# A change to a kernel

A Trainium2 kernel in raw Bass. Each change is traced through the code before it is run; then its result is given, and at the end why.

## The inputs

From the reference program:

~~~python
kernel_name = 'mk_perceiver_d2_seqx_r4_42bd12'
~~~

The reference program's inputs, by name, type and shape:

~~~text
x: float32 [1, 128, 256]
ctx_1024: float32 [1, 12544, 256]
mask_SxS_bc0: bool [128, 128]
L0_xattn_Wq: float32 [256, 256]
L0_xattn_Wk: float32 [256, 256]
L0_xattn_Wv: float32 [256, 256]
L0_xattn_hist_W: float32 [256, 512]
L0_xattn_hist_b: float32 [512]
L0_xattn_hist_ln_g: float32 [512]
L0_xattn_hist_ln_b: float32 [512]
L0_xattn_ctx_W1: float32 [512, 128]
L0_xattn_ctx_b1: float32 [128]
L0_xattn_ctx_W2: float32 [128, 1]
L0_xattn_ctx_b2: float32 [1]
L0_xattn_kg_W1: float32 [512, 256]
L0_xattn_kg_b1: float32 [256]
L0_xattn_kg_ln_g: float32 [256]
L0_xattn_kg_ln_b: float32 [256]
L0_xattn_kg_W2: float32 [256, 144]
L0_xattn_kg_b2: float32 [144]
L0_xattn_proj_W: float32 [256, 256]
L0_xattn_proj_b: float32 [256]
L0_attn_Wh: float32 [256, 256]
L0_attn_bh: float32 [256]
L0_attn_Wq: float32 [256, 256]
L0_attn_bq: float32 [256]
L0_attn_Wk: float32 [256, 256]
L0_attn_bk: float32 [256]
L0_attn_Wv: float32 [256, 256]
L0_attn_bv: float32 [256]
L0_attn_beta: float32 [256]
L0_attn_ln_w: float32 [256]
L0_attn_ln_b: float32 [256]
L0_attn_Wo: float32 [256, 256]
L0_attn_bo: float32 [256]
L0_ffn_Wg: float32 [16, 256]
L0_ffn_We_gate: float32 [16, 128, 256]
L0_ffn_We_up: float32 [16, 128, 256]
L0_ffn_We_down: float32 [16, 256, 128]
L0_ffn_Ws_gate: float32 [512, 256]
L0_ffn_Ws_up: float32 [512, 256]
L0_ffn_Ws_down: float32 [256, 512]
L0_ffn_Wsg: float32 [1, 256]
L1_xattn_Wq: float32 [256, 256]
L1_xattn_bq: float32 [256]
L1_xattn_Wo: float32 [256, 256]
L1_xattn_bo: float32 [256]
L1_attn_w_qkvff: float32 [1280, 256]
L1_attn_w_gated: float32 [256, 256]
L1_attn_b_gated: float32 [256]
L1_attn_w_proj: float32 [256, 256]
L1_attn_b_proj: float32 [256]
L1_attn_gn_w: float32 [256]
L1_attn_gn_b: float32 [256]
L1_attn_w_ff: float32 [256, 512]
L1_attn_rms_w: float32 [256]
L1_ffn_U1: float32 [256, 64]
L1_ffn_V1: float32 [64, 1024]
L1_ffn_b1: float32 [1024]
L1_ffn_U2: float32 [1024, 64]
L1_ffn_V2: float32 [64, 256]
L1_ffn_b2: float32 [256]
~~~

## The kernel

This version passes the check below. Parts that the changes do not touch are left out, as marked.

~~~python
from contextlib import ExitStack
import numpy as np
import concourse.bass as bass
from concourse import mybir
F32 = mybir.dt.float32
F32R = mybir.dt.float32r
U8 = mybir.dt.uint8
U32 = mybir.dt.uint32
ALU = mybir.AluOpType
ACT = mybir.ActivationFunctionType
AX_X = mybir.AxisListType.X
P = 128
T = 128
D = 256
KD = D // P
H = 16
HD = D // H
S = 12544
# ... lines 19 to 21 left out
CH = 256
NCH = S // CH
HB = CH // 2
PW = 2 * CH
NP = -(-NCH // 2)
GC = 8
GP = GC // 2
GW = GC * CH
GROUPS = [(8 * g, 8 * g + 8) for g in range(5)] + [(40, 44), (44, 48), (48, 49)]
NGR = len(GROUPS)
STEADY = 5
FRONT_SLOT = 12
C2 = 512
CT = C2 // P
SUM_AT, MAX_COL, N_STAT = 2 * CT, 2 * CT + 1, 2 * CT + 2
DVE_HEADS = 12
TAPS = (3, 4, 5, 0, 1, 2, 6, 7, 8)
ROW_TOKENS = D // HD
# ... lines 40 to 61 stand in the diff
FH = 1024
class Steps:
    def __init__(self, sem, names):
        self.sem, self.names, self.at = sem, names.split(), 0
    def done(self, ins, name):
        assert self.names[self.at] == name, (self.names[self.at], name)
        self.at += 1
        ins.then_inc(self.sem, 1)
    def wait(self, eng, name):
        eng.wait_ge(self.sem, self.names.index(name) + 1)
def wait_at(eng, sem, value):
    if isinstance(value, int) and value <= 0:
        return
    eng.wait_ge(sem, value)
class Ring:
    def __init__(self, banks):
        self.banks, self.count = banks, 0
    def take(self):
        n = self.count
        self.count += 1
# ... lines 82 to 99 stand in the diff
    for name, width in parts:
        out[name] = (at, width)
        at += width
    return out, at
PE_STEPS = """
bias_mean xn1_t qkv0 kg1 scores0_0 scores0_1 scores0_2 scores0_3 kg_t kg2 shift_down0 shift_down1 shift_down2
shift_down3 shift_up0 shift_up1 shift_up2 shift_up3 prob_t0 prob_t1 prob_t2 prob_t3 pv0 o0_t proj0 xn2_t qkvh1
kv1 num_den gated1_t proj1 xn3_t gates expand0 expand1 contract0 expand2 contract1 expand3 contract2 expand4
# ... lines 108 to 127 stand in the diff
    ("x_q", KD * D), ("x_k", KD * D), ("x_v", KD * D), ("x_proj", KD * D), ("kg1", CT * D), ("kg2", KD * H * 9),
    ("a_kvh", KD * 3 * D), ("a_q", KD * D), ("a_o", KD * D), ("gates", KD * (E + 1)), ("a_bq", KD),
    ("kg_g", D), ("kg_b", D), ("beta", D), ("ln_w", D), ("ln_b", D)])
# ... lines 131 to 137 left out
FFN_PIECE = N_FFN // FFN_PIECES
# ... lines 139 to 145 left out
def constants():
    out = np.zeros((P, N_CONST), np.float32)
    def put(name, values):
        at, width = CONST_COLS[name]
        out[:, at:at + width] = values
# ... lines 151 to 155 left out
    high, low = np.zeros((2, P, 4, P), np.float32)
    for q in range(4):
        for hh in range(2):
            for d in range(HD):
# ... lines 160 to 170 stand in the diff
    half = D // 2
    scale_vec = (np.arange(0, D, 2, dtype=f) + f(0.4 * D)) / f(1.4 * D)
    power = np.arange(-T // 2, T - T // 2, dtype=f) / f(128)
# ... lines 174 to 182 left out
    ahead = np.arange(T)[None, :] - np.arange(T)[:, None]
# ... lines 184 to 186 left out
def build_kernel(nc, k_scratch, v_scratch, ones_scratch, ctx_t, x_in, mask_in, const_in, hist_in, l0_in, rows0_in, xw_in, x_bo_in, x_o_in, l1_in, rows1_in, v_in,
                 tables_in, out):
    with ExitStack() as outer:
        def sem(name):
            return outer.enter_context(nc.semaphore(name))
        def sb(name, shape, dt=F32, scope=outer):
            return scope.enter_context(nc.sbuf_tensor(name, shape, dt))
        bank = outer.enter_context(nc.psum_tensor("bank", [P, 8, 512], F32))
        const = sb("const", [P, N_CONST])
# ... lines 196 to 206 left out
        def part(tile, cols, name, k=None):
            at, width = cols[name]
            view = tile[:, at:at + width]
            return view if k is None else view.rearrange("p (k n) -> p k n", k=k)
        ident = part(const, CONST_COLS, "ident")
        same_head = part(const, CONST_COLS, "same_head")
        head_col = same_head.rearrange("p (h d) -> p h d", d=HD)[:, :, 0]
        iota = part(const, CONST_COLS, "iota")
        ab = ExitStack()
# ... lines 216 to 221 stand in the diff
        g_max = sb("g_max", [P, 1], scope=ab)
        g_w = sb("g_w", [P, NGR], scope=ab)
        la = ExitStack()
# ... lines 225 to 255 left out
        raw.close()
        vst = sb("vst", [P, 2, H, VT, VW], scope=la)
        la.close()
# ... lines 259 to 264 stand in the diff
        att = sb("att", [P, 3, H, T + 2], scope=lb)
# ... lines 266 to 276 stand in the diff
        kern = sb("kern", [P, H, 9], scope=lb)
        kern_m = sb("kern_m", [P, H], scope=lb)
        s_max = sb("s_max", [P, H], scope=lb)
        s_sum = sb("s_sum", [P, H], scope=lb)
# ... lines 281 to 308 left out
        ab.close()
        le = ExitStack()
        q_f = sb("q_f", [P, KD, T], scope=le)
# ... lines 312 to 326 stand in the diff
        k_stack0 = sb("k_stack0", [P, S], F32R, scope=lg)
        k_stack = (k_stack0, k_stack1)
        lg.close()
# ... lines 330 to 367 left out
        dve_s = Steps(sem("dve_steps"), DVE_STEPS)
        act_s = Steps(sem("act_steps"), ACT_STEPS)
# ... lines 370 to 373 left out
        h_bc, h_rw, h_nm, h_eh = sem("h_bc"), sem("h_rw"), sem("h_nm"), sem("h_eh")
        h_w1, h_hid, h_w2, h_lg = sem("h_w1"), sem("h_hid"), sem("h_w2"), sem("h_lg")
# ... lines 376 to 380 left out
        def pairs_of(group):
            lo, hi = GROUPS[group]
            return range(lo // 2, -(-hi // 2))
        def pieces_of(group):
            lo, hi = GROUPS[group]
            at, width = lo % GC * CH, (hi - lo) * CH
            return [(part, c, at + part * GW // 2, min(GW // 2, width - part * GW // 2))
                    for part in range(-(-width // (GW // 2))) for c in range(CT)]
        def pieces_before(n):
            return sum(len(pieces_of(g)) for g, (lo, hi) in enumerate(GROUPS) if hi <= n)
        def w1_bank(i):
            return {NP - 2: 2, NP - 1: 3}.get(i, 5)
        PIECES = sum(len(pieces_of(g)) for g in range(NGR))
        c_kp, c_kf, c_kh, c_kl = sem("c_kp"), sem("c_kf"), sem("c_kh"), sem("c_kl")
        c_vt, c_vc = sem("c_vt"), sem("c_vc")
        k_stored = [sem("k_stored0"), sem("k_stored1")]
        v_stored = [sem("v_stored0"), sem("v_stored1")]
        c_stack = [[sem(f"c_stack{b}{c}") for c in range(CHUNKS)] for b in range(2)]
        c_vals = [sem("c_vals0"), sem("c_vals1")]
        c_max, c_red, c_hm, c_nt = sem("c_max"), sem("c_red"), sem("c_hm"), sem("c_nt")
        c_sc, c_exp, c_wt = sem("c_sc"), sem("c_exp"), sem("c_wt")
        c_ev, c_ot, c_fill, ld_rows0 = sem("c_ev"), sem("c_ot"), [sem("c_fill0"), sem("c_fill1")], sem("ld_rows0")
        c_ones = sem("c_ones")
# ... lines 404 to 410 stand in the diff
                turn_at[s] = exp_ring.take()
        block = outer.enter_context(nc.Block())
        @block.sync
        def _(sp):
            sp.dma_start(const[:, :], const_in).then_inc(ld_const, 16)
            sp.dma_start(hw_W[:, :], hist_in[:, 0:KD * C2]).then_inc(ld_hist, 16)
            sp.dma_start(hw[:, :], hist_in[:, KD * C2:]).then_inc(ld_hist, 16)
            hist_src = ctx_t.rearrange("(k p) s -> p k s", p=P)
            def load_chunk(n):
                wait_at(sp, h_low, n - 1)
                sp.dma_start(hc_raw[:, n % 2], hist_src[:, :, n * CH:(n + 1) * CH]).then_inc(h_loaded[n % 2], 16)
            k_out = k_scratch.rearrange("w (m p) s -> w p m s", p=P)
            def store_keys(n):
                sp.wait_ge(c_kl, n + 1)
                cols = slice(n * CH, (n + 1) * CH)
                sp.dma_start(k_out[0, :, :, cols], k_high[:, n % 2].bitcast(F32)).then_inc(k_stored[n % 2], 16)
                sp.dma_start(k_out[1, :, :, cols], k_low[:, n % 2].bitcast(F32)).then_inc(k_stored[n % 2], 16)
            def store_values(g):
                sp.wait_ge(c_vc, min(VT // 2 * (g + 1), NCH))
# ... lines 430 to 432 left out
            for n in range(NCH + 8):
                if n < NCH:
                    load_chunk(n)
                if n == 1:
                    sp.dma_start(x_wts[:, :], xw_in).then_inc(ld_xw, 16)
# ... lines 438 to 441 left out
                if n == 7:
                    sp.dma_start(x[:, :], x_in).then_inc(ld_small, 16)
                    sp.dma_start(mask_bytes[:, :], mask_in).then_inc(ld_mask, 16)
                    pool_s.wait(sp, "v_ones")
                    sp.dma_start(ones_scratch.rearrange("a (p k) -> (a p) k", k=TILES), ones_tile[:, :]).then_inc(c_ones, 16)
                if n % 6 == 5 and n // 6 - 1 in range(L0_PIECES):
                    lo = (n // 6 - 1) * L0_PIECE
                    hi = min(lo + L0_PIECE, N_L0)
                    sp.dma_start(w0[:, lo:hi], l0_in[:, lo:hi]).then_inc(ld_l0, 16)
            store_values(VG - 1)
            dve_s.wait(sp, "history_done")
            sp.dma_start(rows0[:, :], rows0_in).then_inc(ld_rows0, 16)
            for n in range(FFN_PIECES):
                lo = n * FFN_PIECE
                sp.dma_start(wf[:, lo:lo + FFN_PIECE],
                             l0_in[:, N_L0 + lo:N_L0 + lo + FFN_PIECE]).then_inc(ld_ffn, 16)
# ... lines 458 to 482 stand in the diff
            for c in range(CHUNKS):
                load_keys(0, c)
            dve_s.wait(sp, "x3")
# ... lines 486 to 494 left out
            sp.wait_ge(c_sc, exp_at[EU * (NG - 1) - 1][0] + 1)
            sp.dma_start(x_o[:, :, :], x_o_in.rearrange("(k d) n -> d k n", d=HD)).then_inc(ld_xo, 16)
            sp.dma_start(x_bo[:, :], x_bo_in).then_inc(ld_xo, 16)
            sp.dma_start(w1[:, :], l1_in).then_inc(ld_l1, 16)
            sp.dma_start(rows1[:, :], rows1_in).then_inc(ld_l1, 16)
            sp.dma_start(v_w[:, :], v_in).then_inc(ld_l1, 16)
            sp.dma_start(tab[:, :], tables_in).then_inc(ld_l1, 16)
            dve_s.wait(sp, "x6")
            sp.dma_start(out, x[:, :]).then_inc(stored, 16)
            sp.wait_ge(stored, 16)
        @block.tensor
        def _(pe):
# ... lines 507 to 510 left out
            dve_s.wait(pe, "hist_constants")
            pe.wait_ge(ld_hist, 32)
            pe_s.done(product(bank[:, 4, 0:CT], [(inv_width[:, :], v_hist["b"])]), "bias_mean")
            dve_s.wait(pe, "hist_weights")
            def project(n, half):
# ... lines 516 to 518 left out
                wait_at(pe, h_nm, CT * (n - 2) + 2 * half + 2)
                for c in (2 * half, 2 * half + 1):
                    cols = slice(c * P, (c + 1) * P)
# ... lines 522 to 533 left out
            def spread_rstd(n):
                pe.wait_ge(h_rs, n + 1)
                wait_at(pe, h_rw, n)
                for s in range(2):
                    last = nc.tensor.matmul(bank[:, 4, s * HB:(s + 1) * HB], h_rstd[:, s:s + 1].broadcast_to([P, P]),
                                            ident, start=True, stop=True)
                last.then_inc(h_bc, 1)
            def weight_hidden(i, part_of):
                gb, at, width = i // GP % 2, i % GP * PW, pair_width(i)
                pe.wait_ge(h_eh, CT * i + 2 * part_of + 2)
                if part_of == 0:
                    wait_at(pe, h_hid, i)
                for c in (2 * part_of, 2 * part_of + 1):
                    last = nc.tensor.matmul(bank[:, w1_bank(i), 0:width], w1_hist[:, c, :], eh[:, gb, c, at:at + width],
                                            start=(c == 0), stop=(c == CT - 1))
                if part_of == 1:
                    last.then_inc(h_w1, 1)
            def weight_logit(i):
                width = pair_width(i)
                pe.wait_ge(h_hid, i + 1)
# ... lines 554 to 556 left out
            def keys_product(n):
                b = n % 2
                wait_at(pe, c_vc, n)
                for m in range(KD):
                    cols = slice(m * P, (m + 1) * P)
# ... lines 562 to 565 left out
            def values_turn(n):
                pe.wait_ge(c_kf, n + 1)
                for t in range(2):
                    for m in range(KD):
                        last = nc.tensor.transpose(bank[:, 7, t * D + m * P:t * D + (m + 1) * P],
                                                   k_full[:, n % 2, m, t * P:(t + 1) * P], ident)
                last.then_inc(c_vt, 1)
            dve_s.wait(pe, "x_parts")
            for n in range(NCH):
# ... lines 575 to 581 left out
                if n % 2 == 1 and 0 <= (n - 7) // 2:
                    weight_logit((n - 7) // 2)
                if 0 <= (n - 5) // 2:
# ... lines 585 to 601 stand in the diff
                    last = nc.tensor.transpose(bank[:, at, k * P:(k + 1) * P], src[:, k * P:(k + 1) * P], ident)
                pe_s.done(last, name_out)
            def bias(rows, cols, name, lo=0, width=None):
                at, n = cols[name]
                width = n if width is None else width
                return (ones_row[0:1, :], rows[0:1, at + lo:at + lo + width])
            pe.wait_ge(ld_l0, 16 * L0_PIECES)
            pe.wait_ge(h_nm, CT * NCH)
            turn("xn1", xn, "xn1_t")
            act_s.wait(pe, "xT1")
# ... lines 612 to 617 left out
            dve_s.wait(pe, "cc_wide")
# ... lines 619 to 621 left out
            dve_s.wait(pe, "q_blocks0")
            act_s.wait(pe, "kT0")
# ... lines 624 to 628 left out
            act_s.wait(pe, "kg_h")
# ... lines 630 to 635 left out
            act_s.wait(pe, "v0")
            for n, name in ((0, "shift_down"), (1, "shift_up")):
                for b in range(4):
                    dve_s.wait(pe, f"att0_{b}")
                    if n == 1:
                        act_s.wait(pe, f"down0_{b}")
# ... lines 642 to 644 left out
            for h in range(H):
                if h % 4 == 0:
                    act_s.wait(pe, f"prob0_{h // 4}")
# ... lines 648 to 732 left out
            dve_s.wait(pe, "q4_parts")
            for q in range(4):
                last = product(bank[:, 6 + q // 2, (q % 2) * 2 * T:(q % 2 + 1) * 2 * T],
# ... lines 736 to 763 stand in the diff
                n, at = exp_at[e]
# ... lines 765 to 775 stand in the diff
                pe.wait_ge(c_exp, exp_at[e][0] + 1)
# ... lines 777 to 801 stand in the diff
                        break
                    weigh(e)
                    done_now.append(e)
# ... lines 805 to 815 stand in the diff
            last.then_inc(c_ot, 1)
            dve_s.wait(pe, "o1")
            for h in range(H):
                last = nc.tensor.transpose(bank[0:HD, h // 4, (h % 4) * T:(h % 4 + 1) * T], o1[:, h * HD:(h + 1) * HD],
# ... lines 820 to 848 left out
            for h in range(H):
                if h == 0:
                    act_s.wait(pe, "ffT")
# ... lines 852 to 876 left out
            act_s.wait(pe, "hT")
# ... lines 878 to 881 left out
        def _(act):
            own = [0]
            def link(ins):
                own[0] += 1
                ins.then_inc(act_own, 1)
                act.wait_ge(act_own, own[0])
# ... lines 888 to 909 left out
            def squares(n, half):
# ... lines 911 to 913 left out
                for c in (2 * half, 2 * half + 1):
                    ins = A(square[:, c, :], bank[:, 2 * (n % 2) + half, (c % 2) * CH:(c % 2 + 1) * CH], ACT.Square,
                            bias=b_centered[:, c:c + 1])
                ins.then_inc(h_sq, 1)
            def widen(n):
                act.wait_ge(h_bc, n + 1)
                wait_at(act, h_nm, CT * n)
                A(rstd_wide[:, :], bank[:, 4, 0:CH], ACT.Copy).then_inc(h_rw, 1)
            def weights(group):
                lo, hi = GROUPS[group]
                gb, cols = lo // GC % 2, slice(lo % GC * CH, (lo % GC + hi - lo) * CH)
                act.wait_ge(h_gm, group + 1)
                A(logits[:, gb, cols], logits[:, gb, cols], ACT.Exp,
                  bias=group_stats[:, group, MAX_COL:MAX_COL + 1],
                  accum_out=group_stats[:, group, SUM_AT:SUM_AT + 1]).then_inc(h_p, 1)
            def keys_full(n):
                act.wait_ge(c_kp, n + 1)
                wait_at(act, c_vt, n - 1)
                wait_at(act, c_kl, n - 1)
                for m in range(KD):
                    ins = A(k_full[:, n % 2, m, :], bank[:, 7, m * CH:(m + 1) * CH], ACT.Identity, bias=xb[:, m:m + 1])
                ins.then_inc(c_kf, 1)
            def values_copy(n):
                group, at = divmod(2 * n, VT)
                act.wait_ge(c_vt, n + 1)
                if at == 0:
                    wait_at(act, v_stored[group % 2], 16 * (group // 2))
                if n == 0:
                    pool_s.wait(act, "v_ones")
                A(vst[:, group % 2, :, at:at + 2, 0:HD].rearrange("p h t d -> p t h d"),
                  bank[:, 7, :].rearrange("p (t h d) -> p t h d", t=2, h=H), ACT.Copy).then_inc(c_vc, 1)
            high_part(0)
            high_part(1)
            def group_before(n):
                group = (n - GC - 7) // GC
# ... lines 949 to 972 left out
            widen(NCH - 1)
            hide_act(NP - 4)
            feature_pair(NCH)
            feature_pair(NCH + 1)
# ... lines 977 to 995 stand in the diff
            dve_s.wait(act, "kern_shift")
            act_s.done(A(kern[:, :, :], kern[:, :, :], ACT.Exp), "kern_e")
            for n, name in ((0, "shift_down"), (1, "shift_up")):
# ... lines 999 to 1004 left out
            for h in range(H):
                if h == DVE_HEADS:
                    dve_s.wait(act, "s_max_rest")
                ins = A(conv[:, h, :], conv[:, h, :], ACT.Exp, bias=s_max[:, h:h + 1], accum_out=s_sum[:, h:h + 1])
# ... lines 1009 to 1019 left out
            for r in range(E // ER + 1):
# ... lines 1021 to 1023 left out
                act_s.done(A(silu[:, r % 2], bank[:, 2 + 2 * (r % 2), :].rearrange("p (n t) -> p n t", t=T), ACT.Silu),
                           f"silu{r}")
            def maxima_row(s):
                n, at = turn_at[s]
# ... lines 1028 to 1047 stand in the diff
                    sums_copy(ready)
                    ready = None
                for s in turns:
# ... lines 1051 to 1062 left out
            for c in range(FH // P):
                ins = A(hT[:, c, :], bank[:, 2 + c // 4, (c % 4) * T:(c % 4 + 1) * T], ACT.Gelu_apprx_tanh,
# ... lines 1065 to 1067 left out
        def _(pool):
# ... lines 1069 to 1074 left out
            dve_s.wait(pool, "hist_weights")
            nc.gpsimd.memset(vst[:, :, :, :, HD:VW], 1.0).then_inc(pool_own, 1)
# ... lines 1077 to 1081 left out
            def deviation(n):
                pool.wait_ge(h_ve, n + 1)
                wait_at(pool, h_bc, n)
                TT(h_rstd[:, :], h_var[:, :], half_power[:, 0:1].broadcast_to([P, 2]), ALU.pow).then_inc(h_rs, 1)
# ... lines 1086 to 1099 left out
            def link(ins):
                passed[0] += 1
                ins.then_inc(pool_own, 1)
                pool.wait_ge(pool_own, passed[0])
            rest = H - DVE_HEADS
            theirs = conv[:, DVE_HEADS:H, :]
            for tap in TAPS:
                if tap == 0:
                    act_s.wait(pool, "down0_3")
                if tap == 6:
                    act_s.wait(pool, "up0_3")
                src = att[:, tap // 3, DVE_HEADS:H, tap % 3:tap % 3 + T]
# ... lines 1112 to 1126 left out
        def _(dve):
            V = nc.vector
            own = [0]
            def link(ins):
                own[0] += 1
                ins.then_inc(dve_own, 1)
                dve.wait_ge(dve_own, own[0])
            def done(ins, name):
                dve_s.done(ins, name)
                dve_s.wait(dve, name)
# ... lines 1137 to 1155 left out
            done(V.tensor_tensor(x_low[:, :, :], xw, x_high[:, :, :].bitcast(F32), ALU.subtract), "x_parts")
# ... lines 1157 to 1183 left out
            def logit(i):
                group, at, width = group_of(i), i % GP * PW, pair_width(i)
# ... lines 1186 to 1192 left out
                if i == pairs_of(group)[-1]:
                    dve.wait_ge(h_lg, i + 1)
                    V.tensor_reduce(group_stats[:, group, MAX_COL:MAX_COL + 1],
                                    pair_max[:, gb, pairs_of(group)[0] % GP:i % GP + 1], AX_X,
                                    ALU.max, negate=True).then_inc(h_gm, 1)
            def weighted_sum(group, half, c, lo, width):
                gb = GROUPS[group][0] // GC % 2
                dve.wait_ge(h_p, group + 1)
                part_of = eh[:, gb, c, lo:lo + width]
                V.tensor_tensor_reduce(part_of, part_of, logits[:, gb, lo:lo + width], 1.0, 0.0, ALU.mult, ALU.add,
                                       group_stats[:, group, half * CT + c:half * CT + c + 1]).then_inc(h_ws, 1)
# ... lines 1204 to 1207 left out
                done(V.tensor_scalar(hide[:, :], masked[:, :], NEG, None, ALU.mult), "mask")
# ... lines 1209 to 1213 left out
                    done(V.tensor_scalar(var_eps[:, :], mv[:, 1:2], LN_EPS, None, ALU.add), "var1")
                else:
                    pool_s.wait(dve, "rstd1")
                    done(V.tensor_scalar(xn[:, :], x[:, :], mv[:, 0:1], rstd[:, :], ALU.subtract, ALU.mult), "xn1")
            for n in range(NCH):
# ... lines 1219 to 1223 left out
                group, piece = divmod(n - 2 * GC, GC)
# ... lines 1225 to 1244 left out
            for group, p in left[1:5]:
                weighted_sum(group, *p)
            logit(NP - 3)
            for group, p in left[5:]:
# ... lines 1249 to 1268 stand in the diff
                link(V.bn_aggr(mv[:, :], stats6[:, :]))
                done(V.tensor_scalar(var_eps[:, :], mv[:, 1:2], LN_EPS, None, ALU.add), f"var{n}")
                pool_s.wait(dve, f"rstd{n}")
# ... lines 1272 to 1276 left out
            def turned(b):
                return bank[:, b, 0:D].rearrange("p (k t) -> p k t", k=KD)
            dve.wait_ge(ld_const, 16)
            def head_blocks(out, b, m, name=None):
                ins = V.tensor_tensor(out[:, m], b.unsqueeze(1).broadcast_to([P, 8, T]),
                                      head_col.unsqueeze(2).broadcast_to([P, 8, T]), ALU.mult)
                link(ins) if name is None else done(ins, name)
            def att_rows(b):
                pe_s.wait(dve, f"scores0_{b}")
                done(V.scalar_tensor_tensor(out=att[:, 1, 4 * b:4 * b + 4, 1:T + 1],
# ... lines 1287 to 1301 stand in the diff
            pe_s.wait(dve, "kg1")
            layer_norm("_kg", bank[:, 0, 0:D])
            link(V.tensor_scalar(kg_n[:, :], bank[:, 0, 0:D], mv[:, 0:1], rstd[:, :], ALU.subtract, ALU.mult))
            link(V.tensor_tensor(kg_n[:, :], kg_n[:, :], part(w0, L0_COLS, "kg_g"), ALU.mult))
# ... lines 1306 to 1319 left out
            act_s.wait(dve, "kern_e")
# ... lines 1321 to 1324 left out
            for tap in TAPS:
                if tap == 0:
                    act_s.wait(dve, "down0_3")
                if tap == 6:
                    act_s.wait(dve, "up0_3")
                for h in range(DVE_HEADS):
                    src = att[:, tap // 3, h, tap % 3:tap % 3 + T]
                    if tap == TAPS[0]:
                        ins = V.tensor_scalar(conv[:, h, :], src, kern[:, h, tap:tap + 1], None, ALU.mult)
                    else:
                        dve.wait_ge(dve_own, own[0] - DVE_HEADS + 1)
                        ins = V.scalar_tensor_tensor(out=conv[:, h, :], in0=src, scalar=kern[:, h, tap:tap + 1],
                                                     in1=conv[:, h, :], op0=ALU.mult, op1=ALU.add)
                    ins.then_inc(dve_own, 1)
# ... lines 1339 to 1393 left out
            act_s.wait(dve, "s_gate_e")
# ... lines 1395 to 1400 left out
            def hidden_units(r):
                act_s.wait(dve, f"silu{r}")
# ... lines 1403 to 1406 left out
            def mix(r):
                pe_s.wait(dve, f"contract{r}")
                last = r == E // ER
                for n in range(1 if last else ER):
                    w = s_gate[:, :] if last else score[:, r * ER + n:r * ER + n + 1]
                    ins = V.scalar_tensor_tensor(out=x[:, :], in0=bank[:, 6 + n // 2, (n % 2) * D:(n % 2 + 1) * D],
# ... lines 1413 to 1429 left out
            for m in range(KD):
                link(V.tensor_scalar(q_f[:, m], bank[:, 1, m * T:(m + 1) * T], xb[:, m:m + 1], HD ** -0.5, ALU.add,
                                     ALU.mult))
# ... lines 1433 to 1464 stand in the diff
            link(V.tensor_tensor(acc[:, :, :, :], acc[:, :, :, :], parts[:, :, 1:4:2, 0:VW], ALU.add))
            flat_acc = acc[:, :, :, :].rearrange("p g h c -> p (g h) c")
            link(V.reciprocal(o_den[:, :], flat_acc[:, :, HD]))
# ... lines 1468 to 1512 left out
            act_s.wait(dve, "gate1")
# ... lines 1514 to 1526 left out
def kernel(**inputs):
# ... lines 1528 to 1538 left out
    X, A, F = "L0_xattn_", "L0_attn_", "L0_ffn_"
# ... lines 1540 to 1573 left out
    k_scratch = nc.dram_tensor("k_scratch", (2, D, S), F32, kind="Internal").ap()
    v_scratch = nc.dram_tensor("v_scratch", (H, P, TILES * VW), F32, kind="Internal").ap()
    ones_scratch = nc.dram_tensor("ones_scratch", (1, S), F32, kind="Internal").ap()
# ... lines 1577 to 1579 left out
~~~

## The check

Each version is built for the chip and then run in the instruction-level simulator with its race detector on. The run must end, and the outputs must be finite and agree with the reference within bounds. A version can fail by a data race, a semaphore race, a deadlock, NaN or inf, wrong values, a read of memory that it has not written, or a refusal by the build. The simulator fills memory that was never written with NaN and refuses most reads of bytes that still belong to an earlier tile. The race detector takes semaphore waits and drains, with what follows from them, as order. Queue order serves between TensorE's matmuls and transposes, except in the row-tile case below; on another engine it does not order a compute instruction's write after an earlier compute instruction's read, whatever the distance. It also counts as data races, when nothing orders them, two engines on one PSUM bank and 32-partition quadrant, reads included; two matmuls from different row tiles of one tiling mode into one bank and quadrant; and two Pool instructions in which different Q7 cores both read or both write the same 16 partitions, the cores being counted from each operand's start partition. A wait on an engine's compute instruction covers its earlier compute instructions. Most reads of SBUF or PSUM bytes last written under another tensor's name are refused, padding included.

## Change 1, to the kernel above

~~~diff
--- before.py
+++ after.py
@@ -40,22 +40,20 @@
 NG = H // 2
 VW = HD + 1
 TILES = S // P
-MU = 448
-UNITS = S // MU
-EU = TILES // 2
+UT = 4
+UK = UT * P
+EU = -(-TILES // UT)
 EXPS = NG * EU
 CHUNK = 1792
 CHUNKS = S // CHUNK
-CHUNK_EXPS = EU // CHUNKS
-CHUNK_UNITS = UNITS // CHUNKS
-STEP = 3
-LEAD = 2
-NPB = 12
+STEP = 2
+LEAD = 3
+NPB = 6
 VT = 8
 VG = -(-TILES // VT)
 MAX_ROW = 32
-STACK = 112
-MAX_SLOTS, EXP_BANKS, SUM_BANK = (0, 2), (4, 5, 6), 7
+HEAD_ROWS = 3 * HD + 1
+MAX_BANKS, FIRST_BANKS, EXP_BANKS, SUM_BANK = (0, 1, 2), (0, 1, 2, 3, 4, 5), (3, 5), 7
 SCORE_BANKS = (0, 3, 5, 7)
 E = 16
 ER = 4
@@ -82,18 +80,23 @@
         return n, self.banks[n % len(self.banks)]
     def free(self, n):
         return n - len(self.banks) + 1
+def max_banks(m):
+    ring = FIRST_BANKS if m < EU else MAX_BANKS
+    return [ring[(2 * m + hh) % len(ring)] for hh in range(2)]
+def max_freed(m):
+    return 2 * m + 2 - len(FIRST_BANKS if m < EU else MAX_BANKS)
+def unit_tiles(u):
+    return range(UT * u, min(UT * u + UT, TILES))
 def step_plan():
-    half = UNITS // 2
-    steps, placed, turned = [], half + LEAD, 1
+    steps, placed, turned = [], EU + LEAD, 1
     for j in range(-(-EXPS // STEP)):
         exps = range(STEP * j, min(STEP * j + STEP, EXPS))
         turns = []
-        if turned < NG and placed >= half * (turned + 1):
+        if turned < NG and placed >= EU * (turned + 1):
             turns.append(turned)
             turned += 1
-        due = min(half * NG, half + LEAD + STEP * (j + 1) * half // EU)
-        steps.append((exps, turns, range(placed, due)))
-        placed = max(placed, due)
+        steps.append((exps, turns))
+        placed = min(EXPS, placed + len(exps))
     return steps
 def pack_columns(parts):
     at, out = 0, {}
@@ -108,20 +111,20 @@
 contract3 contract4 xn4_t q4 q4_stack o1_t proj4 xn5_t xr_t gated5 qkv5 ff5 rot_t scores5_0 scores5_1 scores5_2
 scores5_3 y5 y5_t proj5 xn6_t p6 h6 q6 out6"""
 ACT_STEPS = """
-xT1 kT0 g_w v0 kg_h kern_e
+g_w xT1 kT0 v0 kg_h kern_e
 down0_0 down0_1 down0_2 down0_3 up0_0 up0_1 up0_2 up0_3 prob0_0 prob0_1 prob0_2 prob0_3 kq1
 e_gate s_gate_e silu0 silu1 silu2 silu3 silu4 ffT gate1 hT"""
 POOL_STEPS = """
 half_power v_ones rstd1 rstd_kg conv rstd2 rstd_att rstd3 rstd4 rstd5 rms5 gn_rstd rstd6"""
 DVE_STEPS = """
-hist_constants hist_weights x_parts mask var1 xn1 g_shift history_done cc_wide q_blocks0 var_kg kg_n att0_0 att0_1
+hist_constants hist_weights x_parts mask var1 xn1 g_shift cc_wide history_done q_blocks0 var_kg kg_n att0_0 att0_1
 kg_hT att0_2 att0_3 kern_shift kernels s_max s_max_rest probT0 probT1 probT2 probT3 o0 o0T x1 var2 xn2 xT2 v1
 kv_blocks var_att gated1 gT x2 var3 xn3 xT3 g_neg hid0 hid1 mixed0 hid2 mixed1 hid3 mixed2 hid4 mixed3 x3 var4
 xn4 xT4 q4_parts q_max q_stack o1 o1T x5 var5 xn5 xT5 ss5 xr xrT rot k_blocks5 scoreT0 scoreT1 scoreT2
 scoreT3 gn_var y5n yT x5b var6 xn6 xT6 pT qT2 x6"""
 CONST_COLS, N_CONST = pack_columns([
     ("ident", P), ("same_head", P), ("shift_down", P), ("shift_up", P), ("sel_high", 4 * P), ("sel_low", 4 * P),
-    ("iota", E), ("pair_rows", 2)])
+    ("iota", E)])
 HIST_COLS, N_HIST = pack_columns([
     ("W1", CT * P), ("W2", 1), ("b", CT), ("g", CT), ("beta", CT), ("b1", 1), ("b2", 1)])
 L0_COLS, N_L0 = pack_columns([
@@ -160,11 +163,10 @@
                 src = 32 * q + HD * hh + d
                 at = 64 * hh + d
                 high[src, q, at] = high[src, q, at + HD] = 1
-                low[src, q, at + 2 * HD + 1 - hh] = 1
+                low[src, q, at + 2 * HD + 1] = 1
     put("sel_high", high.reshape(P, -1))
     put("sel_low", low.reshape(P, -1))
     put("iota", np.arange(E)[None])
-    put("pair_rows", r[:, None] // 64 == np.arange(2))
     return out
 def tables():
     f = np.float32
@@ -216,6 +218,11 @@
         w0 = sb("w_l0", [P, N_L0], scope=ab)
         group_stats = sb("group_stats", [P, NGR, N_STAT], scope=ab)
         mask_bytes = sb("mask_bytes", [P, T // 4], U32, scope=ab)
+        cc_wide = sb("cc_wide", [P, CT, P], scope=ab)
+        cc = sb("cc", [P, CT], scope=ab)
+        g_one = sb("g_one", [P, 1], scope=ab)
+        g_cc = sb("g_cc", [P, NGR, 2 * CT], scope=ab)
+        g_sum = sb("g_sum", [P, NGR], scope=ab)
         masked = sb("masked", [P, T], scope=ab)
         keep = sb("keep", [P, T], scope=ab)
         hide = sb("hide", [P, T], scope=ab)
@@ -259,6 +266,7 @@
         wf = sb("w_ffn", [P, N_FFN], scope=ab)
         rows0 = sb("rows0", [1, N_ROWS0], scope=ab)
         lb = ExitStack()
+        gone = sb("gone", [P, 1], scope=lb)
         q_blocks = sb("q_blocks", [P, KD, 8, T], scope=lb)
         kT = sb("kT", [P, KD, T], scope=lb)
         v0 = sb("v0", [P, D], scope=lb)
@@ -266,11 +274,6 @@
         conv = sb("conv", [P, H, T], scope=lb)
         tap_part = sb("tap_part", [P, H - DVE_HEADS, T], scope=lb)
         probT = sb("probT", [P, H, T], scope=lb)
-        g_sum = sb("g_sum", [P, NGR], scope=lb)
-        g_cc = sb("g_cc", [P, NGR, 2 * CT], scope=lb)
-        g_one = sb("g_one", [P, 1], scope=lb)
-        cc = sb("cc", [P, CT], scope=lb)
-        cc_wide = sb("cc_wide", [P, CT, P], scope=lb)
         kg_n = sb("kg_n", [P, D], scope=lb)
         kg_h = sb("kg_h", [P, D], scope=lb)
         kg_hT = sb("kg_hT", [P, KD, P], scope=lb)
@@ -312,15 +315,15 @@
         q_h = sb("q_h", [P, KD, T], F32R, scope=le)
         q_l = sb("q_l", [P, KD, T], scope=le)
         q_max = sb("q_max", [P, NG, T], F32R, scope=le)
-        q_stack = sb("q_stack", [P, NG, 2 * T], F32R, scope=le)
-        unit_max = sb("unit_max", [P, 2, UNITS, 2], scope=le)
+        q_stack = sb("q_stack", [P, NG, T], F32R, scope=le)
+        unit_max = sb("unit_max", [P, 2, EU, 2], scope=le)
         neg_max = sb("neg_max", [P, 2, 32], F32R, scope=le)
         o_part = sb("o_part", [P, NG, T], scope=le)
         acc = sb("acc", [P, NG, 2, VW], scope=le)
         o_den = sb("o_den", [P, H], scope=le)
         o1 = sb("o1", [P, D], scope=le)
         o1T = sb("o1T", [HD, H * T], scope=le)
-        prob = sb("prob", [P, NPB, 2, 2 * T], scope=le)
+        prob = sb("prob", [P, NPB, 2, UT * T], scope=le)
         k_stack1 = sb("k_stack1", [P, S], F32R, scope=le)
         vals = sb("vals", [P, 2, 2, TILES * VW + 16], scope=le)
         lg = ExitStack()
@@ -404,7 +407,7 @@
         exp_ring = Ring(EXP_BANKS)
         exp_at, turn_at = {}, {}
         turn_at[0] = exp_ring.take()
-        for exps, turns, groups in step_plan():
+        for exps, turns in step_plan():
             for e in exps:
                 exp_at[e] = exp_ring.take()
             for s in turns:
@@ -458,25 +461,21 @@
             def load_keys(s, c):
                 cols = slice(c * CHUNK, (c + 1) * CHUNK)
                 if s >= 2:
-                    sp.wait_ge(c_sc, exp_at[EU * (s - 2) + CHUNK_EXPS * (c + 1) - 1][0] + 1)
-                for at, which in ((0, 0), (HD, 1)):
+                    sp.wait_ge(c_sc, exp_at[EU * (s - 2) + ((c + 1) * CHUNK - 1) // UK][0] + 1)
+                for at, which in ((0, 0), (HD, 1), (2 * HD + 1, 0)):
                     for hh in range(2):
                         row = 2 * HD * s + HD * hh
                         sp.dma_start(k_stack[s % 2][64 * hh + at:64 * hh + at + HD, cols].bitcast(F32),
                                      k_scratch[which, row:row + HD, cols]).then_inc(c_stack[s % 2][c], 16)
-                for hh in range(2):
-                    row, at = 2 * HD * s + HD * hh, 64 * hh + 2 * HD + 1 - hh
-                    sp.dma_start(k_stack[s % 2][at:at + HD, cols].bitcast(F32),
-                                 k_scratch[0, row:row + HD, cols]).then_inc(c_stack[s % 2][c], 16)
             def load_values(s):
                 if s >= 2:
                     sp.wait_ge(c_wt, EU * (s - 1))
                 sp.dma_start(vals[:, s % 2, :, 0:TILES * VW],
                              v_scratch[2 * s:2 * s + 2].rearrange("h p c -> p h c")).then_inc(c_vals[s % 2], 16)
             def fill(b):
-                sp.dma_start(k_stack[b][MAX_ROW:MAX_ROW + 1, :].bitcast(F32), ones_scratch).then_inc(c_fill[b], 16)
-                sp.dma_start(k_stack[b][MAX_ROW + 1 + HD:64, :].bitcast(F32),
-                             k_scratch[0, 0:64 - MAX_ROW - 1 - HD, :]).then_inc(c_fill[b], 16)
+                for hh in range(2):
+                    row = 64 * hh + MAX_ROW
+                    sp.dma_start(k_stack[b][row:row + 1, :].bitcast(F32), ones_scratch).then_inc(c_fill[b], 16)
             dve_s.wait(sp, "x1")
             sp.wait_ge(c_ones, 16)
             fill(0)
@@ -585,17 +584,18 @@
                     weight_hidden((n - 5) // 2, (n - 5) % 2)
                 keys_product(n)
             mean_square(NCH - 1)
+            weight_hidden(NP - 3, 0)
             spread_rstd(NCH - 1)
+            weight_hidden(NP - 3, 1)
             weight_logit(NP - 4)
-            for i in (NP - 3, NP - 2):
-                weight_hidden(i, 0)
-                weight_hidden(i, 1)
+            weight_hidden(NP - 2, 0)
+            weight_hidden(NP - 2, 1)
             weight_logit(NP - 3)
+            values_turn(NCH - 1)
             weight_hidden(NP - 1, 0)
             weight_hidden(NP - 1, 1)
             weight_logit(NP - 2)
             weight_logit(NP - 1)
-            values_turn(NCH - 1)
             def turn(name_in, src, name_out, at=0, banks=None):
                 dve_s.wait(pe, name_in)
                 for k in range(KD):
@@ -736,28 +736,27 @@
                                [(part(const, CONST_COLS, "sel_high")[:, q * P:(q + 1) * P], q_h[:, :, :].bitcast(F32)),
                                 (part(const, CONST_COLS, "sel_low")[:, q * P:(q + 1) * P], q_l[:, :, :])])
             pe_s.done(last, "q4_stack")
-            max_ring = Ring(MAX_SLOTS)
-            def maximum_group(g):
-                s = g // (UNITS // 2)
-                for u in (2 * g % UNITS, 2 * g % UNITS + 1):
-                    n, at = max_ring.take()
-                    wait_at(pe, c_red, max_ring.free(n))
-                    if u == 0 and s < 2:
-                        pe.wait_ge(c_fill[s], 32)
-                    if u % CHUNK_UNITS == 0:
-                        pe.wait_ge(c_stack[s % 2][u // CHUNK_UNITS], 96 * (s // 2 + 1))
-                    cols = slice(u * MU, (u + 1) * MU)
-                    for hh, rows in ((0, slice(0, 3 * HD + 1)), (1, slice(64, 64 + 3 * HD))):
-                        last = nc.tensor.matmul(bank[:, at + hh, 0:MU], q_max[rows, s, :], k_stack[s % 2][rows, cols],
-                                                start=True, stop=True)
-                    last.then_inc(c_max, 1)
+            head_rows = [slice(64 * hh, 64 * hh + HEAD_ROWS) for hh in range(2)]
+            def maximum(m):
+                s, u = divmod(m, EU)
+                wait_at(pe, c_red, max_freed(m))
+                if u == 0 and s < 2:
+                    pe.wait_ge(c_fill[s], 32)
+                lo, hi = u * UK, min(u * UK + UK, S)
+                if u == 0 or (hi - 1) // CHUNK > (lo - 1) // CHUNK:
+                    pe.wait_ge(c_stack[s % 2][(hi - 1) // CHUNK], 96 * (s // 2 + 1))
+                for hh, at in enumerate(max_banks(m)):
+                    last = nc.tensor.matmul(bank[:, at, 0:hi - lo], q_max[head_rows[hh], s, :],
+                                            k_stack[s % 2][head_rows[hh], lo:hi], start=True, stop=True)
+                last.then_inc(c_max, 1)
             def turn_maxima(s):
                 n, at = turn_at[s]
                 pe.wait_ge(c_hm, s + 1)
                 wait_at(pe, c_exp, exp_ring.free(n))
                 for hh in range(2):
-                    last = nc.tensor.matmul(bank[MAX_ROW:MAX_ROW + 32, at, hh * T:(hh + 1) * T],
-                                            neg_max[:, hh, :].bitcast(F32), ident, start=True, stop=True)
+                    row = 64 * hh + MAX_ROW
+                    last = nc.tensor.matmul(bank[row:row + 32, at, 0:T], neg_max[:, hh, :].bitcast(F32), ident,
+                                            start=True, stop=True)
                 last.then_inc(c_sc, 1)
             def scores(e):
                 s, u = divmod(e, EU)
@@ -765,11 +764,11 @@
                 if u == 0:
                     pe.wait_ge(c_exp, turn_at[s][0] + 1)
                 wait_at(pe, c_exp, exp_ring.free(n))
-                for t in range(2):
-                    k = 2 * u + t
-                    last = nc.tensor.matmul(bank[:, at, t * 2 * T:(t + 1) * 2 * T],
-                                            k_stack[s % 2][0:STACK, k * P:(k + 1) * P], q_stack[0:STACK, s, :],
-                                            start=True, stop=True)
+                for t, k in enumerate(unit_tiles(u)):
+                    for hh in range(2):
+                        last = nc.tensor.matmul(bank[:, at + hh, t * T:(t + 1) * T],
+                                                k_stack[s % 2][head_rows[hh], k * P:(k + 1) * P],
+                                                q_stack[head_rows[hh], s, :], start=True, stop=True)
                 last.then_inc(c_sc, 1)
             def weigh(e):
                 s, u = divmod(e, EU)
@@ -777,25 +776,27 @@
                 if u == 0:
                     pe.wait_ge(c_vals[s % 2], 16 * (s // 2 + 1))
                     wait_at(pe, c_ev, s)
-                for t in range(2):
-                    k = 2 * u + t
+                for t, k in enumerate(unit_tiles(u)):
                     for hh in range(2):
-                        at = 32 * (2 * hh + t)
+                        at = 32 * (2 * hh + k % 2)
                         last = nc.tensor.matmul(bank[at:at + 32, SUM_BANK, 0:T],
                                                 vals[:, s % 2, hh, k * VW:k * VW + 32],
-                                                prob[:, e % NPB, t, hh * T:(hh + 1) * T],
-                                                start=(u == 0), stop=(u == EU - 1))
+                                                prob[:, e % NPB, hh, t * T:(t + 1) * T],
+                                                start=(k < 2), stop=(k >= TILES - 2))
                 last.then_inc(c_wt, 1)
             dve_s.wait(pe, "q_max")
-            for g in range(UNITS // 2):
-                maximum_group(g)
-            for g in range(UNITS // 2, UNITS // 2 + LEAD):
-                maximum_group(g)
+            for m in range(EU + LEAD):
+                maximum(m)
             turn_maxima(0)
             waiting = []
-            for exps, turns, groups in step_plan():
+            for exps, turns in step_plan():
+                ahead = [m for m in range(exps[0] + EU + LEAD, exps[-1] + EU + LEAD + 1) if m < EXPS]
+                for m in ahead[0:1]:
+                    maximum(m)
                 for e in exps:
                     scores(e)
+                for m in ahead[1:]:
+                    maximum(m)
                 done_now = []
                 for e in waiting:
                     if done_now and e % EU == 0:
@@ -805,11 +806,9 @@
                 waiting = waiting[len(done_now):] + list(exps)
                 for s in turns:
                     turn_maxima(s)
-                for g in groups:
-                    maximum_group(g)
             for e in waiting:
                 weigh(e)
-            pe.wait_ge(c_red, NG * UNITS)
+            pe.wait_ge(c_red, 2 * EXPS)
             for g in range(NG):
                 pe.wait_ge(c_ev, g + 1)
                 last = nc.tensor.transpose(bank[:, g // 4, (g % 4) * P:(g % 4 + 1) * P], o_part[:, g, :], ident)
@@ -977,19 +976,20 @@
             hide_act(NP - 3)
             feature_pair(NCH + 2)
             feature_pair(NCH + 3)
+            keys_full(NCH - 1)
             hide_act(NP - 2)
-            keys_full(NCH - 1)
+            values_copy(NCH - 1)
+            weights(STEADY)
             hide_act(NP - 1)
-            for group in range(STEADY, NGR):
-                weights(group)
-            values_copy(NCH - 1)
+            weights(STEADY + 1)
+            weights(STEADY + 2)
+            dve_s.wait(act, "g_shift")
+            act_s.done(A(g_w[:, :], g_w[:, :], ACT.Exp), "g_w")
             pe_s.wait(act, "xn1_t")
             act_s.done(A(xT[:, :, :], bank[:, 0, 0:D].rearrange("p (k t) -> p k t", k=KD), ACT.Copy), "xT1")
             pe_s.wait(act, "qkv0")
             dve_s.wait(act, "history_done")
             act_s.done(A(kT[:, :, :], bank[:, 2, 0:D].rearrange("p (m t) -> p m t", m=KD), ACT.Copy), "kT0")
-            dve_s.wait(act, "g_shift")
-            act_s.done(A(g_w[:, :], g_w[:, :], ACT.Exp), "g_w")
             act_s.done(A(v0[:, :], bank[:, 3, 0:D], ACT.Copy), "v0")
             dve_s.wait(act, "kg_n")
             act_s.done(A(kg_h[:, :], kg_n[:, :], ACT.Gelu), "kg_h")
@@ -1028,20 +1028,22 @@
                 act.wait_ge(c_sc, n + 1)
                 if s == 0:
                     dve_s.wait(act, "q_stack")
-                A(q_stack[MAX_ROW:MAX_ROW + 1, s, :], bank[MAX_ROW:MAX_ROW + 1, at, 0:2 * T],
-                  ACT.Copy).then_inc(c_exp, 1)
+                for hh in range(2):
+                    row = 64 * hh + MAX_ROW
+                    ins = A(q_stack[row:row + 1, s, :], bank[row:row + 1, at, 0:T], ACT.Copy)
+                ins.then_inc(c_exp, 1)
             def exponentials(e):
                 n, at = exp_at[e]
+                width = T * len(unit_tiles(e % EU))
                 act.wait_ge(c_sc, n + 1)
                 wait_at(act, c_wt, e - NPB + 1)
-                A(prob[:, e % NPB, :, :], bank[:, at, :].rearrange("p (u t) -> p u t", u=2),
-                  ACT.Exp).then_inc(c_exp, 1)
+                A(prob[:, e % NPB, :, 0:width], bank[:, at:at + 2, 0:width], ACT.Exp).then_inc(c_exp, 1)
             def sums_copy(s):
                 act.wait_ge(c_wt, EU * (s + 1))
                 A(o_part[:, s, :], bank[:, SUM_BANK, 0:T], ACT.Copy).then_inc(c_ev, 1)
             maxima_row(0)
             ready = None
-            for exps, turns, groups in step_plan():
+            for exps, turns in step_plan():
                 for e in exps:
                     exponentials(e)
                 if ready is not None:
@@ -1249,20 +1251,34 @@
                 weighted_sum(group, *p)
             logit(NP - 2)
             keys_parts(NCH - 1)
+            for p in pieces_of(STEADY)[0:2]:
+                weighted_sum(STEADY, *p)
             logit(NP - 1)
+            for p in pieces_of(STEADY)[2:]:
+                weighted_sum(STEADY, *p)
             gs = group_stats
             dve.wait_ge(h_gm, NGR)
             link(V.tensor_reduce(g_max[:, :], gs[:, :, MAX_COL], AX_X, ALU.min))
             done(V.tensor_scalar(g_w[:, :], gs[:, :, MAX_COL], g_max[:, :], -1.0, ALU.subtract, ALU.mult), "g_shift")
-            for group in range(STEADY, NGR):
-                for p in pieces_of(group):
-                    weighted_sum(group, *p)
+            for p in pieces_of(STEADY + 1):
+                weighted_sum(STEADY + 1, *p)
+            act_s.wait(dve, "g_w")
+            link(V.tensor_tensor(g_sum[:, :], g_w[:, :], gs[:, :, SUM_AT], ALU.mult))
+            link(V.tensor_reduce(g_one[:, :], g_sum[:, :], AX_X, ALU.add))
+            link(V.reciprocal(g_one[:, :], g_one[:, :]))
+            for p in pieces_of(STEADY + 2):
+                weighted_sum(STEADY + 2, *p)
             dve.wait_ge(h_ws, PIECES)
+            link(V.tensor_tensor(g_cc[:, :, :], gs[:, :, 0:2 * CT], g_w[:, :].unsqueeze(2).broadcast_to([P, NGR, 2 * CT]),
+                                 ALU.mult))
+            link(V.tensor_reduce(cc[:, :], g_cc[:, :, :].rearrange("p g (h c) -> p c (g h)", c=CT), AX_X, ALU.add))
+            link(V.tensor_scalar(cc[:, :], cc[:, :], g_one[:, :], None, ALU.mult))
+            done(V.tensor_copy(cc_wide[:, :, :], cc[:, :].unsqueeze(2).broadcast_to([P, CT, P])), "cc_wide")
             for b in range(2):
                 dve.wait_ge(k_stored[b], 32 * ((NCH + 1 - b) // 2))
                 dve.wait_ge(v_stored[b], 16 * ((VG + 1 - b) // 2))
             dve.wait_ge(pe_s.sem, 1)
-            done(V.memset(g_one[:, :], 0.0), "history_done")
+            done(V.memset(gone[:, :], 0.0), "history_done")
             def layer_norm(n, src=None):
                 src = x if src is None else src
                 link(V.bn_stats(stats6[:, :], src))
@@ -1287,15 +1303,6 @@
                                             in0=bank[:, 4 + b, :].rearrange("p (h t) -> p h t", t=T), scalar=HD ** -0.5,
                                             in1=keep[:, :].unsqueeze(1).broadcast_to([P, 4, T]),
                                             op0=ALU.mult, op1=ALU.mult), f"att0_{b}")
-            act_s.wait(dve, "g_w")
-            link(V.tensor_tensor(g_sum[:, :], g_w[:, :], gs[:, :, SUM_AT], ALU.mult))
-            link(V.tensor_reduce(g_one[:, :], g_sum[:, :], AX_X, ALU.add))
-            link(V.reciprocal(g_one[:, :], g_one[:, :]))
-            link(V.tensor_tensor(g_cc[:, :, :], gs[:, :, 0:2 * CT], g_w[:, :].unsqueeze(2).broadcast_to([P, NGR, 2 * CT]),
-                                 ALU.mult))
-            link(V.tensor_reduce(cc[:, :], g_cc[:, :, :].rearrange("p g (h c) -> p c (g h)", c=CT), AX_X, ALU.add))
-            link(V.tensor_scalar(cc[:, :], cc[:, :], g_one[:, :], None, ALU.mult))
-            done(V.tensor_copy(cc_wide[:, :, :], cc[:, :].unsqueeze(2).broadcast_to([P, CT, P])), "cc_wide")
             pe_s.wait(dve, "qkv0")
             head_blocks(q_blocks, bank[:, 1, 0:T], 0)
             head_blocks(q_blocks, bank[:, 1, T:2 * T], 1, "q_blocks0")
@@ -1433,32 +1440,33 @@
             link(V.tensor_copy(q_h[:, :, :], q_f[:, :, :]))
             done(V.tensor_tensor(q_l[:, :, :], q_f[:, :, :], q_h[:, :, :].bitcast(F32), ALU.subtract), "q4_parts")
             pe_s.wait(dve, "q4_stack")
-            pair_rows = part(const, CONST_COLS, "pair_rows")
             stacked = bank[:, 6:8, :].rearrange("p b (q m t) -> p (b q) m t", q=2, t=T)
             def by_pair(tile):
                 return tile.rearrange("p (m q) t -> p q m t", m=KD)
             done(V.tensor_copy(by_pair(q_max[:, :, :]), stacked), "q_max")
-            for hh in range(2):
-                ins = V.tensor_scalar(by_pair(q_stack[:, :, hh * T:(hh + 1) * T]), stacked, pair_rows[:, hh:hh + 1],
-                                      None, ALU.mult)
-                link(ins) if hh == 0 else done(ins, "q_stack")
-            max_ring = Ring(MAX_SLOTS)
-            def reduce_unit(s, u):
-                n, at = max_ring.take()
-                dve.wait_ge(c_max, n + 1)
+            done(V.tensor_copy(by_pair(q_stack[:, :, :]), stacked), "q_stack")
+            def reduce_unit(m):
+                s, u = divmod(m, EU)
+                width = min(UK, S - u * UK)
                 if u == 0:
                     wait_at(dve, c_hm, s - 1)
-                V.tensor_reduce(unit_max[:, s % 2, u, :], bank[:, at:at + 2, 0:MU], AX_X, ALU.max,
-                                negate=True).then_inc(c_red, 1)
-                if u == UNITS - 1:
-                    dve.wait_ge(c_red, n + 1)
+                dve.wait_ge(c_max, m + 1)
+                at = max_banks(m)
+                if s == 0:
+                    V.tensor_reduce(unit_max[:, 0, u, :], bank[:, at[0]:at[0] + 2, 0:width], AX_X, ALU.max,
+                                    negate=True).then_inc(c_red, 2)
+                else:
+                    for hh in range(2):
+                        V.tensor_reduce(unit_max[:, s % 2, u, hh:hh + 1], bank[:, at[hh], 0:width], AX_X, ALU.max,
+                                        negate=True).then_inc(c_red, 1)
+                if u == EU - 1:
+                    dve.wait_ge(c_red, 2 * m + 2)
                     if s > 0:
                         dve.wait_ge(c_sc, turn_at[s - 1][0] + 1)
                     V.tensor_reduce(neg_max[:, :, 0], unit_max[:, s % 2, :, :].rearrange("p u h -> p h u"), AX_X,
                                     ALU.min).then_inc(c_hm, 1)
-            for s in range(NG):
-                for u in range(UNITS):
-                    reduce_unit(s, u)
+            for m in range(EXPS):
+                reduce_unit(m)
             dve.wait_ge(c_ot, 1)
             parts = bank[:, 0:2, :].rearrange("p b (g q c) -> p (b g) q c", g=4, q=4)
             link(V.tensor_copy(acc[:, :, :, :], parts[:, :, 0:4:2, 0:VW]))
~~~

### Trace

1. Hunks in order.
- Constants: `MU`, `UNITS`, `STACK` and `MAX_SLOTS` go. `UT=4`, `UK=512`, `EU=25`, `EXPS=200`, `STEP=2`, `LEAD=3`, `NPB=6`, `HEAD_ROWS=49`, and new bank rings.
- `max_banks`, `max_freed`, `unit_tiles`; `step_plan` loses its third element.
- Step names: `g_w` moves first in ACT, and `cc_wide` before `history_done` in DVE.
- `pair_rows` goes; `low` uses row offset 33 for both heads.
- `cc_wide`, `cc`, `g_one`, `g_cc`, `g_sum` move from scope `lb` to `ab`; `gone` is added in `lb`.
- `q_stack` halves, `unit_max` and `prob` change shape.
- SP: `load_keys` and `fill`.
- PE history tail: `weight_hidden(NP - 3, 0)` moves ahead of `spread_rstd(NCH - 1)`, and `values_turn` moves earlier.
- PE attention: `maximum`, `turn_maxima`, `scores`, `weigh`.
- ACT tail reordered; `maxima_row` and `exponentials` reshaped.
- DVE tail reordered; `reduce_unit` rewritten.

2. Bank ring of the maxima. For m=0,1,2 the pairs are (0,1), (2,3), (4,5), and m=3 returns to (0,1) after `max_freed(3)=2`. The first-head reduction adds 2 per unit, so 2 means unit 0 is read. At m=25 the ring of three gives banks 2 and 0 with a wait for 49, met only when unit 24 has brought the count to 50. At m=26 the halves 52 and 53 use banks 1 and 2 and wait for 51; half 50, in bank 2, is the 51st. The two heads come from row tiles 0 and 64, but a reuse of a bank always passes through `c_max`, the reduction and `c_red`. The ring holds.

3. `then_inc(c_red, 2)`: is an increment of 2 by VectorE legal? The Trainium skill's overview says compute semaphores increment by 1. Whether the builder refuses 2 is not shown, so this remains a doubt and not a finding.

4. Score operands. Stack rows per head are 0-15 high, 16-31 low, 32 ones, 33-48 high. `high[src, q, at]`, `at + HD` and `low[..., at + 33]` match them. Six loads per chunk give 96, and two fills give 32, as waited. Only rows 0:49 and 64:113 are read, and all are written. `max_freed`, `head_rows` and the selectors agree.

5. `turn_maxima(0)` writes bank 3, which `FIRST_BANKS` also used. It waits `c_hm >= 1`, which follows every reduction of head pair 0. `scores(0)` takes banks 5 and 6. Bank 6 was read for `q_stack`, and `maxima_row(0)` waits for that step before the `c_exp` that `scores(0)` needs. Ordered.

6. Moved tiles. `g_sum`, `g_one` and `cc` are now written before `history_done`. They sit in `ab`, declared ahead of `la`, so they no longer lie in bytes that `la` frees. `gone` is written only after the store waits. No stale bytes appear there.

7. PE history tail, with NCH=49 and NP=25. The printed order is now: loop, `mean_square(48)`, `weight_hidden(22, 0)`, `spread_rstd(48)`, `weight_hidden(22, 1)`, `weight_logit(21)`. The question is what `weight_hidden(22, 0)` waits for. Its lines are `pe.wait_ge(h_eh, CT * i + 2 * part_of + 2)`, which is 90, and `if part_of == 0: wait_at(pe, h_hid, i)`, which is `h_hid >= 22`.

8. Which instruction brings `h_hid` to 22? `weight_logit(i)` waits `h_hid >= i + 1`, so the hidden values of pair i are announced as count i+1. Count 22 therefore belongs to pair 21, which is NP-4. The in-loop trips agree: n=47 runs `weight_hidden(21, 0)` and waits for 21, and n=48 runs `weight_hidden(21, 1)`, whose `h_w1` lets pair 21 be activated. The body of `hide_act` is left out, but it is the ACT stage for a pair, and its printed tail calls are NP-4, NP-3, NP-2 and NP-1, one per remaining pair.

9. ACT's tail is printed as `widen(NCH - 1)`, `hide_act(NP - 4)`, `feature_pair(NCH)`, and on. The diff leaves these lines alone. `widen(48)` begins `act.wait_ge(h_bc, n + 1)`, which is `h_bc >= 49`. The increment is `last.then_inc(h_bc, 1)` in `spread_rstd`, once per n, so the 49th is `spread_rstd(48)`.

10. Join the two queues. PE stops at `weight_hidden(22, 0)` until `hide_act(21)` has run. ACT reaches `hide_act(21)` only after `widen(48)`. `widen(48)` needs `spread_rstd(48)`, which stands behind the stopped PE wait. PE's own waits are in its instruction order, and the Trainium skill gives PE's reordering as a pull-ahead of weight loads only; matmuls stay in program order. No instruction can slip past.

11. Can another path raise `h_hid`? If a later stage on another engine made the increment for pair 21, it would still consume the output of `hide_act(21)`. An earlier call for pair 21 in the left-out loop would duplicate the printed call. Before the change, `spread_rstd(48)` came first, then `weight_logit(21)`, then `weight_hidden(22, 0)`, which matches ACT's order exactly. The cycle is new.

12. Remaining tail, briefly. The moved `values_turn(48)` waits `c_kf >= 49` from `keys_full(48)`, which ACT now issues before `hide_act(23)`. `weight_hidden(23, *)` precedes it on PE and needs `hide_act(22)`, already past. DVE's `weighted_sum(5)` before `logit(24)` needs `weights(5)`, whose `h_gm >= 6` comes from `logit(21)`. These would form no further cycle.

13. Weighing. The cycle `h_hid` (22), `h_bc` (49) between PE and ACT holds on every schedule, and it is met before the attention section where the doubt on the increment of 2 lies at run time. A build refusal of that increment is possible but unsupported by the code. Forecast: the run hangs at the end of the history loop, PE waiting in `weight_hidden(NP - 3, 0)` and ACT in `widen(NCH - 1)`.

Verdict before the run: it deadlocks (chance of passing: 5 in 100).

### Result

The version deadlocked.

~~~text
DeadlockException: Deadlock detected!
simulate(): machine quiescent with 19 timeline(s) still parked — deadlock:
  Core 0: ACT waits for PE, PE waits for ACT.
  Core 0: ACT is stuck at I-9644 (EventSemaphore, just before kernel.py:920): h_bc (Sem128) is 48 and must be >= 49. PE I-3608 (Matmult, kernel.py:537) would add 1, but comes 4 instructions after I-3603, where PE is stuck.
  Core 0: PE is stuck at I-3603 (Matmult, kernel.py:546): h_hid (Sem133) is 21 and must be >= 22. ACT I-9648 (Activation, kernel.py:901) would add 1, but comes 3 instructions after I-9644, where ACT is
~~~

## Trying a fix

Steps 7 to 10 found this fault. PE at I-3603, in `weight_hidden(NP - 3, 0)`, sees `h_hid` 21 of 22; ACT at I-9644, in `widen(NCH - 1)`, sees `h_bc` 48 of 49. A repair has to put `spread_rstd(NCH - 1)` ahead of that call.

~~~diff
--- before.py
+++ after.py
@@ -585,6 +585,6 @@
                 keys_product(n)
             mean_square(NCH - 1)
+            spread_rstd(NCH - 1)
             weight_hidden(NP - 3, 0)
-            spread_rstd(NCH - 1)
             weight_hidden(NP - 3, 1)
             weight_logit(NP - 4)
~~~

The 49th `h_bc` now precedes the wait for `h_hid` 22, so `widen(48)` and then `hide_act(21)` can run. `weight_logit(21)` still follows both halves of pair 22, which likely need only features already normalised. The moved `values_turn(48)` and `keys_full(48)` appear acyclic. The remaining risk is a hidden fault in the rewritten attention, such as the increment of 2 on `c_red`; its bank and count arithmetic holds, so a pass is likely. Chance of passing: 81 in 100.

The patched version passed the check.

The pass confirms that the swap clears the wait cycle between PE and ACT; the patched version was not run on a chip. It cures the fault. It gives up issuing pair 22's first half before `spread_rstd(48)`, while both halves still precede `weight_logit(21)`. The forecast's "likely need only features already normalised" was a guess at left-out lines. Issuing `hide_act(NP - 4)` before `widen(NCH - 1)` on ACT is another place to mend, untried, so the words "has to" in the try are too strict. No run tested the other hunks alone.

## Why change 1 failed

The rule comes from the code and the message: an in-order queue cannot reach an increment that stands behind its own unmet wait. Before the change, `spread_rstd(NCH - 1)` came first on PE, as `widen(NCH - 1)` comes before `hide_act(NP - 4)` on ACT.

A chip would hang too: the semaphore values and both queue orders are the program's own, and the tensor engine page of the Trainium skill allows only weight loads to be pulled ahead.

The trace in hindsight. Steps 7 to 10 decided it, and they hold. Steps 8 and 11 rested on the left-out body of `hide_act`; the message confirms that ACT makes the missing `h_hid` increment after its stuck wait.

Step 3's doubt on `then_inc(c_red, 2)` is settled for the build and the simulator, since the patched version keeps that line. Steps 2, 4, 5 and 6 cover code that the patched version also keeps. The remaining tail order of step 12, unchanged by the patch, ran through once the two calls were swapped.

To carry over. When work is moved earlier in an in-order queue, take each semaphore count it waits for to the instruction that raises it, on whatever engine. Check that neither that instruction nor anything ahead of it in its queue waits, directly or through a further engine, on work now behind the moved wait.
